# A change to a kernel

A Trainium2 kernel in raw Bass. Each change is traced through the code before it is run; then its result is given, and at the end why.

## The inputs

From the reference program:

~~~python
kernel_name = 'mk_seq_postln_d1_jaxref_r4_ed1e14'
~~~

The reference program's inputs, by name, type and shape:

~~~text
L0_attn_x: float32 [8, 512, 256]
L0_attn_Wqkv: float32 [256, 768]
L0_attn_Wout: float32 [256, 256]
L0_ffn_w1_w: float32 [1024, 256]
L0_ffn_w1_s: float32 [1024]
L0_ffn_w2_w: float32 [1024, 256]
L0_ffn_w2_s: float32 [1024]
L0_ffn_h1_w: float32 [1024, 1024]
L0_ffn_h1_s: float32 [1024]
L0_ffn_h2_w: float32 [1024, 1024]
L0_ffn_h2_s: float32 [1024]
L0_ffn_w3_w: float32 [256, 1024]
L0_ffn_w3_s: float32 [256]
~~~

## The kernel

This version passes the check below. Parts that the changes do not touch are left out, as marked.

~~~python
from contextlib import ExitStack
import numpy as np
import concourse.bass as bass
from concourse import mybir
ALU = mybir.AluOpType
ACT = mybir.ActivationFunctionType
AX = mybir.AxisListType
F32 = mybir.dt.float32
F32R = mybir.dt.float32r
U8 = mybir.dt.uint8
P = 128
NB = 8
TB = 512
NT = TB // P
D = 256
KD = D // P
H = 16
HD = D // H
HALF = HD // 2
# ... lines 20 to 24 left out
GH = 4
NG = H // GH
STEPS = NG * NT
SLOT = 64
PARTS = 3 * HD
H8 = H // 2
# ... lines 31 to 49 left out
LAG_NORM, LAG_TURN, LAG_WEIGH = 2, 3, 4
NPROB = 3
FFN_AT = 24
# ... lines 53 to 66 left out
RAW_STEP = (7, 12, 17) + tuple(FFN_AT + (4 * j - 6) // 3 for j in range(NRING, SLOTS))
STEP_END = FFN_AT + 16 * NB + 1
# ... lines 69 to 75 left out
OPENS = (0, 2, 3, 5)
# ... lines 77 to 95 left out
def gelu_order():
    order = {}
    for K in range(-4, TILES * PAIRS):
        p, kappa = divmod(K, TILES)
        for name, kk in raw_gelus(kappa):
            pair = p + 1 if kappa >= 24 else p
            if pair < PAIRS:
                order[pair, name, kk] = len(order)
    return order
GELU_NO = gelu_order()
def att_block(T, step):
    b, r = divmod(T - step, STEPS)
    return b if r == 0 and 0 <= b < NB else None
def split_block(T):
    b = att_block(T, SPLIT_X)
    return 2 if T == SPLIT_2 else b if b is not None and b > 2 else None
def proj_block(T, step):
    if att_block(T + 1, step) == NB - 1:
# ... lines 114 to 119 stand in the diff
    uses = []
    for kind, steps in (("A", QK_A), ("B", QK_B), ("V", V_STEP), ("P", PROJ_STEP), ("N", TURN_STEP)):
        for n, step in enumerate(steps):
            b = (proj_block if kind == "P" else att_block)(T, step)
            if b is not None and (b > 0 or step >= 0) and ((kind, n) in EARLY and (kind, b) != ("P", NB - 1)) == early:
                uses.append((kind, b, n))
    return uses
def misc_order():
    order = []
    for T in range(FFN_AT + 16 * NB):
        order += misc_uses(T, True) + misc_uses(T, False)
    return order
# ... lines 132 to 135 left out
def unit_of(idx):
    if idx < GLU_UNITS:
        return ("U" if idx % 4 >= 2 else "G"), 2 * (idx // 4) + idx % 2
    return "H", idx - GLU_UNITS
def slot_units(j):
    return 4 * (j + 1) if j < 4 else GLU_UNITS + j - 3
def wait_count(eng, sem, count):
    if count > 0:
        eng.wait_ge(sem, count)
def build(nc, x, xT, wqkv, wout, wffn, wh2, w3, s1, s2, sh1, sh2, s3, cos, sin, lower, upper, bias, ident, out):
    x_v = x.rearrange("(b t p) d -> b p t d", b=NB, t=NT)
    out_v = out.rearrange("(b t p) d -> b p t d", b=NB, t=NT)
    with ExitStack() as ctx:
# ... lines 149 to 153 left out
        x1_d = scratch("x1_d", (NB, P, NT, D))
# ... lines 155 to 159 left out
        def sb(name, shape, dt=F32, at=None):
            size = int(np.prod(shape[1:])) * (1 if dt == U8 else 4)
            if at is None:
                at = cursor[0]
                cursor[0] += (size + 31) // 32 * 32
            return nc.alloc_sbuf_tensor_at(name, shape, dt, offset=at)
        def bank(name):
            return ctx.enter_context(nc.psum_tensor(name, [P, 512], F32))
        def sem(name):
            return ctx.enter_context(nc.semaphore(name))
# ... lines 170 to 203 left out
        v_s = [sb(f"v_s{i}", [P, NT, H, HD, 2]) for i in range(2)]
        merged_s = [sb(f"merged_s{i}", [P, GH, P]) for i in range(2)]
        prob = [sb(f"prob{i}", [P, GH, P]) for i in range(NPROB)]
        probT = [sb(f"probT{j}", [P, GH, 2 * P]) for j in range(NT)]
        low = [sb(f"low{i}", [P, GH]) for i in range(2)]
        total = [sb(f"total{i}", [P, GH]) for i in range(2)]
        inv = [sb(f"inv{i}", [P, GH]) for i in range(2)]
        head_hi = [sb(f"head_hi{i}", [P, TB], F32R) for i in range(2)]
        head_lo = [sb(f"head_lo{i}", [P, TB], F32R) for i in range(2)]
        attT_hi, attT_lo = sb("attT_hi", [P, KD, TB], F32R), sb("attT_lo", [P, KD, TB], F32R)
        wo_hi, wo_lo = sb("wo_hi", [P, KD, D], F32R), sb("wo_lo", [P, KD, D], F32R)
        x_s = sb("x_s", [P, NT, D])
        bias_s = sb("bias_s", [P, P])
        take_s, lower_s, upper_s = (sb(n, [P, P], U8) for n in ("take_s", "lower_s", "upper_s"))
        a_end = cursor[0]
        assert a_end <= nc.sbuf_usable_end, a_end
        cursor[0] = zone_h0
        wq_f = sb("wq_f", [P, KD, 3 * D])
        wo_f = sb("wo_f", [P, KD, D])
# ... lines 223 to 228 stand in the diff
        cursor[0] = zone_q
        op_hi, op_lo = [], []
        def operand_slot(i):
            op_hi.append(sb(f"op_hi{i}", [P, QK, TB], F32R))
            op_lo.append(sb(f"op_lo{i}", [P, QK, TB], F32R))
        for i in range(2):
            operand_slot(i)
        wc_hi_lo, wc_raw = [], []
        for i in range(NW):
            wc_raw.append(sb(f"wc_raw{i}", [P, TB], at=cursor[0] + 4 * TB))
            wc_hi_lo.append(sb(f"wc{i}", [P, 2, TB], F32R))
# ... lines 240 to 252 left out
        x1_s = sb("x1_s", [P, NT, D])
        y_s = sb("y_s", [P, NT, D])
# ... lines 255 to 259 left out
        ps_probT, ps_head, ps_misc = banks[5], banks[6], banks[7]
        ps_first = {("A", 0): banks[0], ("B", 0): banks[1], ("A", 1): banks[2], ("B", 1): banks[6],
                    ("V", 0): banks[7], ("V", 1): banks[5]}
        ps_tile = (banks[7], banks[0], banks[1], banks[2])
        ps_y = (banks[3:5], banks[5:7])
        ps_half = (ps_tile[QK - 1], ps_y[0][0])
        N_CONST = 9
        const_in, const_set, zero_set = sem("const_in"), sem("const_set"), sem("zero_set")
        turns_in, x0_in, x0_hi, x0_split = sem("turns_in"), [sem("x00_in"), sem("x01_in")], sem("x0_hi"), sem("x0_split")
        wattn_in = [sem("wq0_in"), sem("wq1_in"), sem("wo_in")]
        wattn_hi, wattn_split = sem("wattn_hi"), sem("wattn_split")
        xT_in, xT_hi_ready, xT_ready = sem("xT_in"), sem("xT_hi_ready"), sem("xT_ready")
        x_in = sem("x_in")
        first_done, misc_done = sem("first_done"), sem("misc_done")
        rope_read, rope_sum, qk_high, qk_low = sem("rope_read"), sem("rope_sum"), sem("qk_high"), sem("qk_low")
# ... lines 275 to 280 stand in the diff
        inv_ready, prob_ready = sem("inv_ready"), sem("prob_ready")
        head_hi_ready, att_in = sem("head_hi_ready"), [sem("att_in0"), sem("att_in1")]
        res_read = sem("res_read")
        stats_ready, mean_ready, rstd_step, rstd_ready = (
            sem("stats_ready"), sem("mean_ready"), sem("rstd_step"), sem("rstd_ready"))
        x1_ready, x1_out = sem("x1_ready"), sem("x1_out")
        bx_hi_ready, bx_ready = sem("bx_hi_ready"), sem("bx_ready")
        w_in = [sem(f"w_in{i}") for i in range(NRING)]
        w_hi_ready, w_split = sem("w_hi_ready"), sem("w_split")
        w_out = [sem(f"w_out{i}") for i in range(NRING)]
        ffn_done, tanh_ready, silu_ready, gate_ready = (
            sem("ffn_done"), sem("tanh_ready"), sem("silu_ready"), sem("gate_ready"))
# ... lines 293 to 316 left out
        def move_whole(eng, g, r):
            for j in range(2):
                at, lo = HALF * (GH * g + r + 2 * j), SLOT * r
                for qk in range(2):
                    eng.dma_start(qk_s[g][lo:lo + HD, qk, j].bitcast(F32),
# ... lines 322 to 330 left out
        def _(sp):
# ... lines 332 to 357 left out
            def load_qk(b, hg):
                g, hf = 4 * b + hg, hg // 2
                sp.wait_ge(qk_out, QK_STORES * halves_made(b, hf))
                wait_count(sp, score_done, 8 * (g - 2))
                for qk in range(2):
                    for r in range(2):
                        h0 = qk * H8 + 4 * (hg % 2) + r
# ... lines 365 to 378 left out
            def move_heads(b, hg):
                g = NG * b + hg
# ... lines 381 to 383 left out
                rows = slice(64 * (hg % 2), 64 * (hg % 2) + 64)
                for dst, src in ((attT_hi, head_hi), (attT_lo, head_lo)):
                    sp.dma_start(dst[rows, hg // 2, :].bitcast(F32),
# ... lines 387 to 415 left out
            def load_raws(K):
                p, kappa = divmod(K, TILES)
# ... lines 418 to 421 left out
            def load_w(c):
                p, t = divmod(c, TILES)
                o, m = divmod(t, QK)
# ... lines 425 to 461 left out
            for T in range(STEP_END):
# ... lines 463 to 475 left out
                for hg in range(NG):
                    b = att_block(T, HEAD_STEP[hg])
                    if b is not None:
                        move_heads(b, hg)
                if T == 2:
                    load_qk(0, 2)
                for hg in range(NG):
                    b = att_block(T, QK_LOAD[hg])
                    if b is not None and (b > 0 or hg == 3):
                        load_qk(b, hg)
# ... lines 486 to 503 left out
                if T == W3_STEP:
                    sp.wait_ge(head_done, STEPS * NB)
# ... lines 506 to 530 left out
            for G in range(TILES * PAIRS):
                p, t = divmod(G, TILES)
# ... lines 533 to 548 left out
        def _(pe):
            def passes(w_h, w_l, a_h, a_l):
                return (w_h, a_h), (w_h, a_l), (w_l, a_h)
            def project_qk(acc, hf, second, kc):
                at = 2 * P * hf + P * second
                for n, (w, a) in enumerate(passes(wq_hi[:, kc, at:at + P], wq_lo[:, kc, at:at + P],
                                                  xT_hi[:, kc, :], xT_lo[:, kc, :])):
                    mm = pe.matmul(acc[:, :], w, a, start=(kc == 0 and n == 0), stop=(kc == KD - 1 and n == 2))
                return mm
            def project_v(acc, pair, kc):
                for u in range(2):
                    t = slice((2 * pair + u) * P, (2 * pair + u + 1) * P)
                    for n, (w, a) in enumerate(passes(wq_hi[:, kc, 2 * D:3 * D], wq_lo[:, kc, 2 * D:3 * D],
                                                      xT_hi[:, kc, t], xT_lo[:, kc, t])):
                        mm = pe.matmul(acc[:, u * D:(u + 1) * D], a, w, start=(kc == 0 and u == 0 and n == 0),
                                       stop=(kc == KD - 1 and n == 2), skip_group_check=True)
                return mm
            def project_out(acc, pair):
                for u in range(2):
                    t = slice((2 * pair + u) * P, (2 * pair + u + 1) * P)
                    for kc in range(KD):
                        for n, (w, a) in enumerate(passes(wo_hi[:, kc, :], wo_lo[:, kc, :],
                                                          attT_hi[:, kc, t], attT_lo[:, kc, t])):
                            mm = pe.matmul(acc[:, u * D:(u + 1) * D], a, w,
                                           start=(u == 0 and kc == 0 and n == 0),
                                           stop=(kc == KD - 1 and n == 2), skip_group_check=True)
                return mm
            def misc_free(no):
                if no == 0:
                    pe.wait_ge(v_ready, 2)
# ... lines 579 to 582 left out
                elif kind == "V":
                    pe.wait_ge(v_ready, 2 * b + n + 1)
# ... lines 585 to 588 left out
            def misc(kind, b, n):
# ... lines 590 to 593 left out
                if kind in "AB":
                    pe.wait_ge(xT_ready, b)
                    for kc in range(KD):
                        mm = project_qk(ps_misc, n, kind == "B", kc)
                elif kind == "V":
                    pe.wait_ge(xT_ready, b)
                    for kc in range(KD):
                        mm = project_v(ps_misc, n, kc)
                elif kind == "P":
                    for i in range(2):
                        pe.wait_ge(att_in[i], 32 * KD * (b + 1))
                    if acc is ps_score[0]:
                        pe.wait_ge(merged, 2 * STEPS * NB)
                    mm = project_out(acc, n)
                else:
                    pe.wait_ge(x1_ready, 2 * b + 2)
                    for t in range(NT):
                        mm = pe.transpose(acc[:, t * P:(t + 1) * P], x_s[:, t, n * P:(n + 1) * P], ident_s[:, :])
                mm.then_inc(misc_done, 1)
            def scores(T):
                b, s = divmod(T, STEPS)
                g, i = T // NT, s % NT
# ... lines 616 to 619 left out
                for j in range(2):
                    for r in range(2):
                        if j == 0:
                            wait_count(pe, merged, 2 * (T - 1) + r + 1)
                        lo = SLOT * r
                        rows = slice(lo, lo + (HD if g < WHOLE else PARTS))
                        q, k = src[rows, 0, j, i * P:(i + 1) * P], src[rows, 1, j, k0:k0 + 2 * P]
                        if g < WHOLE:
                            q, k = q.bitcast(F32), k.bitcast(F32)
                        mm = pe.matmul(ps_score[r][:, j * 2 * P:(j + 1) * 2 * P], q, k, start=True, stop=True)
                        if j == 1:
                            mm.then_inc(score_done, 1)
            def prob_transpose(T):
                pe.wait_ge(prob_ready, T + 1)
                if T == 0:
# ... lines 635 to 640 stand in the diff
            def weigh(b, hg, j):
                if j == 0:
                    pe.wait_ge(v_ready, 2 * b + 2)
                    if b == 0 and hg == 0:
                        pe.wait_ge(rope_read, 4)
# ... lines 646 to 651 stand in the diff
                                   probT[j][:, c, 0:n], start=(j == 0), stop=(j == NT - 1),
                                   skip_group_check=True)
                mm.then_inc(head_done, 1)
            def weigh_behind(T):
                b, s = divmod(T, STEPS)
                i = s % NT
                if T + LAG_WEIGH < FFN_AT:
                    tiles = ((), (0,), (1,), (2, 3))[i]
                else:
# ... lines 661 to 666 stand in the diff
                if idx < 3 and b == 0:
                    pe.wait_ge(rope_read, 4)
                    return
                if idx < 3:
                    pe.wait_ge(h1_ready, KH * (b - 1) + 5 + idx + 1)
                    return
                kind, m = unit_of(idx - 3)
                read = {"G": silu_ready, "U": gate_ready, "H": h1_ready}[kind]
                pe.wait_ge(read, KH * b + m + 1)
            def ring_ready(b, j):
                if b == 0:
                    pe.wait_ge(w_split, j + 1)
                else:
                    pe.wait_ge(w_in[j % NRING], w_count(b, j))
            def piece(b, q):
                if q < GLU_UNITS:
                    idx, part, j = q, 0, q // 4
                else:
                    h, part = H_FIRST[q - GLU_UNITS] if q < GLU_UNITS + 8 else divmod(q - GLU_UNITS, 4)
# ... lines 686 to 693 left out
                for u in range(2):
# ... lines 695 to 705 left out
                    for n, (w, a) in enumerate(passes(hi[:, at:at + P], lo[:, at:at + P], a_h, a_l)):
                        mm = pe.matmul(acc[:, :], w, a, start=(first and n == 0), stop=(last and n == 2))
                if q < GLU_UNITS or part == 3:
                    mm.then_inc(ffn_done, 1)
# ... lines 710 to 712 left out
            zeros = probT[NT - 1][:].rearrange("p c n -> p (c n)")
            pe.wait_ge(zero_set, 1)
# ... lines 715 to 719 left out
            pe.wait_ge(x0_split, 2)
            pe.wait_ge(wattn_split, 2)
            for second, kind in enumerate("AB"):
                project_qk(ps_first[kind, 0], 0, second, 1).then_inc(first_done, 1)
            project_qk(ps_first["A", 1], 1, 0, 1).then_inc(first_done, 1)
            for kc in range(KD):
                mm = project_qk(ps_first["B", 1], 1, 1, kc)
            mm.then_inc(first_done, 1)
            pe.wait_ge(wattn_split, 3)
            for pair in range(2):
                for kc in range(KD):
# ... lines 731 to 737 stand in the diff
                scores(T)
                uses = misc_uses(T, True) + misc_uses(T, False)
                last = [use for use in uses if (use[0], use[2]) in RAMP_LAST]
                for use in uses:
                    if use not in last:
                        misc(*use)
                if not uses or T == FFN_AT - 1:
                    warm(ps_ffn[2], wq_hi[:, 0, 0:P], wq_hi[:, 1, 0:TB],
                         WARM_WHOLE if T < WHOLE * NT else WARM_STEP)
                if T >= LAG_TURN:
                    prob_transpose(T - LAG_TURN)
# ... lines 749 to 752 left out
            for T in range(FFN_AT):
                attention_step(T)
            for T in range(FFN_AT, STEP_END):
                if T < STEPS * NB:
                    scores(T)
                b, f = divmod(T - FFN_AT, STEPS)
                if T < STEPS * NB + LAG_WEIGH:
                    weigh_behind(T - LAG_WEIGH)
                if T < STEPS * NB + LAG_TURN:
                    prob_transpose(T - LAG_TURN)
# ... lines 763 to 775 left out
            def third(U):
                p, u = divmod(U, ROWS)
                b, m = 2 * p + (u >= KH), u if u < KH else (QK + u - KH if u < KH + QK else u - KH - QK)
                pe.wait_ge(h2_split, U + 1)
                for t in range(NT):
# ... lines 781 to 785 left out
                    for n, (w, a) in enumerate(passes(w3_hi[:, m, :], w3_lo[:, m, :],
                                                      h2_hi[U % NH2][:, tok], h2_lo[U % NH2][:, tok])):
                        mm = pe.matmul(ps_y[b % 2][t // 2][:, (t % 2) * D:(t % 2 + 1) * D], a, w,
                                       start=(u % KH == 0 and t % 2 == 0 and n == 0),
                                       stop=(u % KH == KH - 1 and n == 2), skip_group_check=True)
                    if u % KH == KH - 1 and t % 2 == 1:
                        mm.then_inc(y_done, 1)
# ... lines 793 to 809 left out
            def halved_tile(G):
                p, t = divmod(G, TILES)
# ... lines 812 to 817 left out
                for half in range(2):
                    tok = HALVES[half]
                    for kk in range(QK):
                        at = slice(kk * P, (kk + 1) * P)
                        for n, (wt, a) in enumerate(passes(w[:, 0, at], w[:, 1, at],
                                                           op_hi[(PRODUCTS * p + o) % NOP][:, kk, tok],
                                                           op_lo[(PRODUCTS * p + o) % NOP][:, kk, tok])):
                            mm = pe.matmul(ps_half[half][:, tok], wt, a, start=(o == 5 and kk == 0 and n == 0),
                                           stop=(kk == QK - 1 and n == 2), skip_group_check=True)
                    if o == 6 and half == 0:
                        mm.then_inc(h2_mm, 1)
                        third(ROWS * PAIRS - 4)
                        third(ROWS * PAIRS - 3)
                mm.then_inc(h2_mm, 1)
            def tile(G):
                p, t = divmod(G, TILES)
                o, m = divmod(t, QK)
# ... lines 835 to 841 left out
                for kk in range(QK):
# ... lines 843 to 845 left out
                    for n, (wt, a) in enumerate(passes(w[:, 0, at], w[:, 1, at],
                                                       op_hi[O % NOP][:, kk, :], op_lo[O % NOP][:, kk, :])):
                        mm = pe.matmul(ps_tile[m][:, :], wt, a, start=(o in OPENS and kk == 0 and n == 0),
                                       stop=(kk == QK - 1 and n == 2), skip_group_check=True)
                mm.then_inc(h2_mm, 1)
            pe.wait_ge(head_read, NG * NB)
            pe.wait_ge(mask_done, STEPS * NB)
            pe.wait_ge(merged, 2 * STEPS * NB)
# ... lines 854 to 866 left out
        def _(act):
            def stage_v(b, pair, src):
                wait_count(act, head_done, STEPS * (b - 1))
                dst = v_s[b % 2][:, 2 * pair:2 * pair + 2].rearrange("p t h d x -> p (t h d) x")
                act.activation(dst[:, :, 0], src[:, :], ACT.Copy).then_inc(v_ready, 1)
            def qk_top(b, hf):
# ... lines 873 to 875 left out
                act.activation(dst[:], rope_p[:], ACT.Copy).then_inc(qk_high, 1)
            def copy_scores(T):
                for r in range(2):
                    act.wait_ge(score_done, 2 * T + r + 1)
                    wait_count(act, exp_done, T - 1)
                    act.activation(merged_s[T % 2][:, r::2, :],
                                   ps_score[r][:, :].rearrange("p (h n) -> p h n", h=2)[:, :, P:2 * P],
                                   ACT.Copy).then_inc(copied, 1)
            def exponentials(T):
                act.wait_ge(low_ready, T + 1)
                wait_count(act, probT_done, T - NPROB + 1)
                wait_count(act, inv_ready, T - 1)
                for c in range(GH):
                    a = act.activation(prob[T % NPROB][:, c, :], merged_s[T % 2][:, c, :], ACT.Exp,
# ... lines 890 to 895 stand in the diff
                wait_count(act, att_in[g % 2], 32 * (g // 2))
                act.activation(head_hi[g % 2][:, :], ps_head[:, :], ACT.Copy).then_inc(head_hi_ready, 1)
            def bx_top(b, kc):
                act.wait_ge(misc_done, MISC_NO["N", b, kc] + 1)
                wait_count(act, ffn_done, UNITS * (b - 1) + GLU_UNITS)
                act.activation(bx_hi[:, kc, :], misc_bank("N", b, kc)[:, :], ACT.Copy).then_inc(bx_hi_ready, 1)
            def gate_tanh(b, m):
                act.wait_ge(ffn_done, UNITS * b + glu_unit(m, 0) + 1)
                wait_count(act, gate_ready, KH * b + m - 1)
                act.activation(silu_s[m % 2][:], ps_ffn[glu_unit(m, 0) % 3][:, :], ACT.Tanh,
                               scale=s1_half[:, m:m + 1]).then_inc(tanh_ready, 1)
            def h0_top(b, m):
# ... lines 908 to 913 stand in the diff
                act.activation(h0_hi[:, m, :], h0_s[m % 2][:], ACT.Copy).then_inc(h0_hi_ready, 1)
            def h1_copy(b, m):
                idx = GLU_UNITS + m
                act.wait_ge(ffn_done, UNITS * b + idx + 1)
                if m < 2:
                    act.wait_ge(h0_split, KH * (b + 1))
                else:
                    act.wait_ge(h1_out[m % 2], 16 * (KH // 2 * b + m // 2))
                act.activation(h1_s[m % 2][:], ps_ffn[idx % 3][:, :], ACT.Copy).then_inc(h1_ready, 1)
            def weight_top(j):
                act.wait_ge(w_in[j % NRING], w_count(0, j))
                act.activation(ring_hi[j % NRING][:], ring_raw[j % NRING][:], ACT.Copy).then_inc(w_hi_ready, 1)
# ... lines 926 to 931 left out
            def raw_gelus_of(K):
                p, kappa = divmod(K, TILES)
# ... lines 934 to 937 left out
            def operand_top(K):
                p, kappa = divmod(K, TILES)
                o, kk = divmod(kappa, QK)
# ... lines 941 to 951 left out
                act.activation(op_hi[O % NOP][:, kk, :], source[o][:, kk, :], ACT.Copy).then_inc(op_high, 1)
            def w_top(c):
                act.wait_ge(wc_in[c % NW], 16 * (c // NW + 1))
                act.activation(wc_hi_lo[c % NW][:, 0, :], wc_raw[c % NW][:], ACT.Copy).then_inc(wc_hi, 1)
            def tile_read(G):
                p, t = divmod(G, TILES)
                m = t % QK
                act.wait_ge(h2_mm, G + 1)
                if t < QK:
                    act.activation(u2[:, m, :], ps_tile[m][:, :], ACT.Copy).then_inc(p1_ready, 1)
# ... lines 962 to 967 left out
            def h2_top(U):
                act.wait_ge(h2_ready, U + 1)
                wait_count(act, w3_done, U - NH2 + 1)
                act.activation(h2_hi[U % NH2][:], h2_s[U % NH2][:], ACT.Copy).then_inc(h2_hi_ready, 1)
            def sum_gelu(U):
                p, u = divmod(U, ROWS)
                m = u if u < KH else (QK + u - KH if u < KH + QK else u - KH - QK)
                if U == ROWS * PAIRS - 1:
                    for half in range(2):
# ... lines 977 to 982 left out
                        act.activation(h2_hi[U % NH2][:, tok], h2_s[U % NH2][:, tok], ACT.Copy).then_inc(h2_hi_ready, 1)
# ... lines 984 to 989 left out
            act.activation(wq_hi[:, 0], wq_f[:, 0], ACT.Copy).then_inc(wattn_hi, 1)
            for kc in range(KD):
                act.wait_ge(x0_in[kc], 16)
                act.activation(xT_hi[:, kc], xT_raw[:, kc], ACT.Copy).then_inc(x0_hi, 1)
            act.wait_ge(wattn_in[1], 16)
            for cols in (slice(0, 2 * D), slice(2 * D, 3 * D)):
                act.activation(wq_hi[:, 1, cols], wq_f[:, 1, cols], ACT.Copy).then_inc(wattn_hi, 1)
# ... lines 997 to 1003 left out
            for T in range(STEP_END):
                f = (T - FFN_AT) % STEPS
# ... lines 1006 to 1010 left out
                if a is not None and a > 0:
                    bx_top(a, 1)
                if b is not None:
                    for m in SILU_EARLY.get(f, ()):
                        gate_tanh(b, m)
                for n in range(2):
                    a = att_block(T, V_STEP[n] + 1)
                    if a is not None and a > 0:
                        act.wait_ge(misc_done, MISC_NO["V", a, n] + 1)
                        stage_v(a, n, ps_misc)
                if T < STEPS * NB and T % NT:
# ... lines 1022 to 1027 stand in the diff
                a = att_block(T, TURN_STEP[0])
                if a is not None:
                    bx_top(a, 0)
                    if a == 0:
                        bx_top(a, 1)
                for hg in range(NG):
                    a = att_block(T, HEAD_STEP[hg])
                    if a is not None:
                        head_top(a, hg)
                for m in range(KH):
                    done = ffn_block(T, H1_STEP[m])
                    if done is not None:
# ... lines 1040 to 1047 left out
                if T == WO_STEP:
                    act.wait_ge(wattn_in[2], 16)
                    act.activation(wo_hi[:], wo_f[:], ACT.Copy).then_inc(wattn_hi, 1)
# ... lines 1051 to 1053 left out
                if T == W3_SPLIT:
                    act.wait_ge(w3_scaled, 1)
                    act.activation(w3_hi[:], w3_raw[:], ACT.Copy).then_inc(w3_high, 1)
# ... lines 1057 to 1074 left out
        def _(dve):
# ... lines 1076 to 1091 left out
                        rope_second(ps_misc)
            def merge(T):
                for r in range(2):
                    dst = merged_s[T % 2][:, r::2, :]
                    src = ps_score[r][:, :].rearrange("p (h n) -> p h n", h=2)[:, :, 0:P]
                    if T % NT == 0:
                        dve.wait_ge(score_done, 2 * T + r + 1)
                        wait_count(dve, exp_done, T - 1)
                        dve.tensor_tensor(dst, src, bias_s[:].unsqueeze(1).broadcast_to([P, 2, P]),
                                          ALU.add).then_inc(merged, 1)
                    else:
                        dve.wait_ge(copied, 2 * (T - T // NT - 1) + r + 1)
# ... lines 1104 to 1112 stand in the diff
                turned = ps_probT[:, :].rearrange("p (c n) -> p c n", c=GH)
                dve.wait_ge(probT_done, T + 1)
# ... lines 1115 to 1121 stand in the diff
            def inverse(T):
                dve.wait_ge(exp_done, T + 1)
                wait_count(dve, prob_ready, T - 1)
                dve.reciprocal(inv[T % 2][:], total[T % 2][:]).then_inc(inv_ready, 1)
            def head_low(b, hg):
                g = NG * b + hg
                dve.wait_ge(head_hi_ready, g + 1)
                dve.tensor_tensor(head_lo[g % 2][:, :], ps_head[:, :], head_hi[g % 2][:, :].bitcast(F32),
                                  ALU.subtract).then_inc(head_read, 1)
            def residual(b, pair):
                dve.wait_ge(misc_done, MISC_NO["P", b, pair] + 1)
                if pair == 0:
                    dve.wait_ge(x_in, 16 * (b + 1))
                r = x_s[:, 2 * pair:2 * pair + 2, :]
                dve.tensor_tensor(r, misc_bank("P", b, pair)[:, :].rearrange("p (t d) -> p t d", t=2), r,
                                  ALU.add).then_inc(res_read, 1)
# ... lines 1138 to 1146 left out
            def normed(src, mv, pair, b, rstd_sem, ready):
                dve.wait_ge(rstd_sem, 2 * b + pair + 1)
                for u in range(2):
                    t = 2 * pair + u
                    op = dve.tensor_scalar(src[:, t, :], src[:, t, :], mv[:, t, 0:1], rstd[:, t:t + 1],
                                           ALU.subtract, ALU.mult)
                op.then_inc(ready, 1)
            def bx_low(b, kc):
                dve.wait_ge(bx_hi_ready, KD * b + kc + 1)
                dve.tensor_tensor(bx_lo[:, kc, :], misc_bank("N", b, kc)[:, :], bx_hi[:, kc, :].bitcast(F32),
                                  ALU.subtract).then_inc(bx_ready, 1)
# ... lines 1158 to 1173 left out
            def weight_bottom(j):
                dve.wait_ge(w_hi_ready, j + 1)
                dve.tensor_tensor(ring_lo[j % NRING][:], ring_raw[j % NRING][:], ring_hi[j % NRING][:].bitcast(F32),
                                  ALU.subtract).then_inc(w_split, 1)
            def operand_bottom(K):
                p, kappa = divmod(K, TILES)
                o, kk = divmod(kappa, QK)
                O = PRODUCTS * p + o
                dve.wait_ge(op_high, K + 1)
                dve.tensor_tensor(op_lo[O % NOP][:, kk, :], source[o][:, kk, :], op_hi[O % NOP][:, kk, :].bitcast(F32),
                                  ALU.subtract).then_inc(op_split, 1)
            def sum_t1(K):
                p, kappa = divmod(K, TILES)
# ... lines 1187 to 1189 left out
                dve.tensor_tensor(r2[:, kk, :], r2[:, kk, :], r0[:, kk, :], ALU.subtract).then_inc(t1_ready, 1)
            dve.wait_ge(wattn_hi, 1)
            dve.tensor_tensor(wq_lo[:, 0], wq_f[:, 0], wq_hi[:, 0].bitcast(F32), ALU.subtract).then_inc(wattn_split, 1)
            for kc in range(KD):
                dve.wait_ge(x0_hi, kc + 1)
                dve.tensor_tensor(xT_lo[:, kc], xT_raw[:, kc], xT_hi[:, kc].bitcast(F32),
                                  ALU.subtract).then_inc(x0_split, 1)
            for part, cols in enumerate((slice(0, 2 * D), slice(2 * D, 3 * D))):
                dve.wait_ge(wattn_hi, part + 2)
                dve.tensor_tensor(wq_lo[:, 1, cols], wq_f[:, 1, cols], wq_hi[:, 1, cols].bitcast(F32),
                                  ALU.subtract).then_inc(wattn_split, 1)
            dve.wait_ge(turns_in, 32)
            def first_rotate(hf, dst):
# ... lines 1203 to 1210 left out
                dve.tensor_tensor(rope_p[:, 1, :], second[:, :], cos_s[:], ALU.mult).then_inc(rope_read, 1)
                dve.wait_ge(rope_read, 2 * hf + 2)
                dve.tensor_tensor(dst[:, 0, :], rope_p[:, 0, :], rope_q[:, 0, :], ALU.subtract)
                dve.tensor_tensor(dst[:, 1, :], rope_p[:, 1, :], rope_q[:, 1, :], ALU.add).then_inc(rope_sum, 1)
            first_rotate(0, half0)
            first_rotate(1, rope_p)
            dve.wait_ge(const_in, 16 * N_CONST)
            dve.tensor_scalar(take_s[:], bias_s[:], 1.0, None, ALU.is_gt)
            dve.tensor_scalar(lower_s[:], lower_f[:], 0.5, None, ALU.is_gt)
            dve.tensor_scalar(upper_s[:], upper_f[:], 0.5, None, ALU.is_gt).then_inc(const_set, 1)
            dve.memset(neg_half[:], -0.5).then_inc(const_set, 1)
            dve.tensor_scalar(s1_half[:], s1_s[:], 0.5, None, ALU.mult).then_inc(const_set, 1)
# ... lines 1223 to 1229 stand in the diff
                if LAG_NORM <= T < STEPS * NB + LAG_NORM:
                    inverse(T - LAG_NORM)
                if b is not None:
                    for m in GATE_EARLY.get(f, ()):
                        gating(b, m)
                a = proj_block(T, PROJ_STEP[1] + 1)
                if a is not None:
                    residual(a, 1)
                a = att_block(T, TURN_STEP[1] + 1)
                if a is not None and a > 0:
                    bx_low(a, 1)
                if b is not None:
                    for m in SILU_EARLY.get(f, ()):
                        swish(b, m)
                if T >= FFN_AT:
                    rotations(T)
                if T < STEPS * NB:
                    merge(T)
                if T < FFN_AT - 1:
# ... lines 1249 to 1254 stand in the diff
                a = proj_block(T, PROJ_STEP[0] + 1)
                if a is not None:
                    normed(x_s, meanvar, 0, a, rstd_ready, x1_ready)
                a = att_block(T, TURN_STEP[0])
                if a is not None:
                    bx_low(a, 0)
                    if a == 0:
                        bx_low(a, 1)
                if T == FFN_AT - 1:
                    rotations(T)
                for hg in range(NG):
                    a = att_block(T, HEAD_STEP[hg])
                    if a is not None:
                        head_low(a, hg)
# ... lines 1269 to 1282 left out
                if T == WO_STEP + 1:
                    dve.wait_ge(wattn_hi, 4)
                    dve.tensor_tensor(wo_lo[:], wo_f[:], wo_hi[:].bitcast(F32), ALU.subtract).then_inc(wattn_split, 1)
# ... lines 1286 to 1292 left out
                if T == W3_SPLIT:
                    dve.wait_ge(w3_high, 1)
                    dve.tensor_tensor(w3_lo[:], w3_raw[:], w3_hi[:].bitcast(F32), ALU.subtract).then_inc(w3_split, 1)
# ... lines 1296 to 1304 left out
            def tile_sum(G):
                p, t = divmod(G, TILES)
                o, m = divmod(t, QK)
# ... lines 1308 to 1339 left out
            def last_bottom(half):
# ... lines 1341 to 1343 left out
                dve.tensor_tensor(h2_lo[U % NH2][:, tok], h2_s[U % NH2][:, tok], h2_hi[U % NH2][:, tok].bitcast(F32),
                                  ALU.subtract).then_inc(h2_split, 1)
            def h2_bottom(U):
                dve.wait_ge(h2_hi_ready, U + 1)
                wait_count(dve, w3_done, U - NH2 + 1)
                dve.tensor_tensor(h2_lo[U % NH2][:], h2_s[U % NH2][:], h2_hi[U % NH2][:].bitcast(F32),
                                  ALU.subtract).then_inc(h2_split, 1)
            units = {TILES * p + tile_of(u): ROWS * p + u for p in range(PAIRS) for u in range(ROWS)}
            for G in range(TILES * PAIRS + 2):
                p, t = divmod(G, TILES)
# ... lines 1354 to 1375 left out
        def _(pool):
            def rotate(b, hf):
                n = 2 * b + hf
                pool.wait_ge(rope_read, 2 * n + 2)
                pool.tensor_tensor(rope_p[:, 0, :], rope_p[:, 0, :], rope_q[:, 0, :], ALU.subtract)
                pool.tensor_tensor(rope_p[:, 1, :], rope_p[:, 1, :], rope_q[:, 1, :], ALU.add).then_inc(rope_sum, 1)
            def qk_bottom(b, hf):
# ... lines 1383 to 1386 left out
                pool.tensor_tensor(lo[:], rope_p[:], hi[:].bitcast(F32), ALU.subtract).then_inc(qk_low, 1)
            def x_bottom(b):
                pool.wait_ge(xT_hi_ready, b)
                pool.tensor_tensor(xT_lo[:], xT_raw[:], xT_hi[:].bitcast(F32), ALU.subtract).then_inc(xT_ready, 1)
            def h0_bottom(b, m):
                pool.wait_ge(h0_hi_ready, KH * b + m + 1)
                pool.tensor_tensor(h0_lo[:, m, :], h0_s[m % 2][:], h0_hi[:, m, :].bitcast(F32),
                                   ALU.subtract).then_inc(h0_split, 1)
            def weight_bottom(j):
                pool.wait_ge(w_hi_ready, j + 1)
                pool.tensor_tensor(ring_lo[j % NRING][:], ring_raw[j % NRING][:], ring_hi[j % NRING][:].bitcast(F32),
                                   ALU.subtract).then_inc(w_split, 1)
# ... lines 1399 to 1406 left out
                pool.tensor_tensor(y, v, neg_half[:, ab], ALU.pow).then_inc(step, 1)
                pool.wait_ge(step, n + 2)
                pool.tensor_tensor(t, y, y, ALU.mult).then_inc(step, 1)
                pool.wait_ge(step, n + 3)
                pool.tensor_tensor(t, t, v, ALU.mult).then_inc(step, 1)
                pool.wait_ge(step, n + 4)
                pool.nop(nofuse=True)
                pool.tensor_scalar(t, t, -0.5, 1.5, ALU.mult, ALU.add).then_inc(step, 1)
                pool.wait_ge(step, n + 5)
                pool.tensor_tensor(r, y, t, ALU.mult).then_inc(ready, 1)
            def normalise(T):
                pool.wait_ge(inv_ready, T + 1)
# ... lines 1419 to 1424 stand in the diff
                                   ALU.mult).then_inc(w3_scaled, 1)
            def sums_of_weights(m, part):
                a11, a12, a21, a22 = wa[m][:, 0:TB], wa[m][:, TB:2 * TB], wb[m][:, 0:TB], wb[m][:, TB:2 * TB]
                if part == 0:
                    pool.wait_ge(wa_in[m], 32)
                    pool.tensor_tensor(a22, a21, a22, ALU.add).then_inc(s_step, 1)
                    pool.wait_ge(s_step, 4 * m + 1)
                    pool.tensor_tensor(a21, a11, a21, ALU.subtract).then_inc(s_step, 1)
                else:
                    pool.wait_ge(s_step, 4 * m + 2)
                    pool.tensor_tensor(a11, a22, a11, ALU.subtract).then_inc(s_step, 1)
                    pool.wait_ge(s_step, 4 * m + 3)
                    pool.tensor_tensor(a12, a12, a11, ALU.subtract).then_inc(s_step, 1)
            def operand_sums(K):
                p, kappa = divmod(K, TILES)
                if 4 <= kappa < 8:
# ... lines 1441 to 1443 left out
                    pool.tensor_tensor(r4[:, kk, :], r3[:, kk, :], r2[:, kk, :], ALU.subtract).then_inc(t3_ready, 1)
                if 5 <= kappa < 9:
                    kk = kappa - 5
                    pool.wait_ge(t1_ready, QK * p + kk + 1)
                    pool.wait_ge(op_split, TILES * p + kk + 1)
                    pool.tensor_tensor(r0[:, kk, :], r3[:, kk, :], r2[:, kk, :], ALU.subtract).then_inc(t2_ready, 1)
                if 12 <= kappa < 16:
                    kk = kappa - 12
                    pool.wait_ge(t2_ready, QK * p + kk + 1)
                    pool.wait_ge(op_split, TILES * p + QK + kk + 1)
                    pool.tensor_tensor(r1[:, kk, :], r1[:, kk, :], r0[:, kk, :], ALU.subtract).then_inc(n4_ready, 1)
            def w_bottom(c):
                pool.wait_ge(wc_hi, c + 1)
                pool.tensor_tensor(wc_hi_lo[c % NW][:, 1, :], wc_raw[c % NW][:],
                                   wc_hi_lo[c % NW][:, 0, :].bitcast(F32), ALU.subtract).then_inc(wc_split, 1)
            for pt in probT[::-1]:
# ... lines 1460 to 1471 stand in the diff
                        rotate(a, hf)
                a = proj_block(T, PROJ_STEP[0])
                if a is not None:
                    inverse_deviation(a, 0, meanvar, mean_ready, rstd_step, rstd_ready)
                a = proj_block(T, PROJ_STEP[1] + 1)
                if a is not None:
                    inverse_deviation(a, 1, meanvar, mean_ready, rstd_step, rstd_ready)
                if b is not None:
                    for m in HIGH_STEP.get(f, ()):
                        h0_bottom(b, m)
                for hf in range(2):
                    a = att_block(T, QK_B[hf] + 2)
# ... lines 1484 to 1503 left out
            for G in range(TILES * PAIRS):
                p, t = divmod(G, TILES)
# ... lines 1506 to 1515 left out
def constants():
    theta = (1.0 / 10000.0 ** (np.arange(HALF, dtype=np.float32) / HALF)).astype(np.float32)
    freqs = np.arange(TB, dtype=np.float32)[:, None] * theta[None, :]
    scale = np.array([-1.0 / np.sqrt(HD), 1.0], np.float32)[:, None, None, None]
# ... lines 1520 to 1564 left out
~~~

## The check

Each version is built for the chip and then run in the instruction-level simulator with its race detector on. The run must end, and the outputs must be finite and agree with the reference within bounds. A version can fail by a data race, a semaphore race, a deadlock, NaN or inf, wrong values, a read of memory that it has not written, or a refusal by the build. The simulator fills memory that was never written with NaN and refuses most reads of bytes that still belong to an earlier tile.

## Change 1, to the kernel above

~~~diff
--- before.py
+++ after.py
@@ -114,6 +114,9 @@
         return NB - 1
     b = att_block(T, step)
     return b if b != NB - 1 else None
+def plain_count(T):
+    T = min(T, STEPS - 1)
+    return T - T // NT
 def ffn_block(T, step=0):
     return att_block(T, FFN_AT + step)
 def misc_uses(T, early):
@@ -223,6 +226,8 @@
         lower_f, upper_f = sb("lower_f", [P, P]), sb("upper_f", [P, P])
         half1_hi, half1_lo = sb("half1_hi", [P, 2, TB], F32R), sb("half1_lo", [P, 2, TB], F32R)
         half0 = sb("half0", [P, 2, TB])
+        vdiff = sb("vdiff", [P, NT - 1, H, HD, 2])
+        pair_min = [sb(f"pair_min{i}", [P, GH, P // 2]) for i in range(2)]
         assert cursor[0] <= zone_h0_end
         cursor[0] = zone_q
         wa, wb = ([sb(f"{n}{m}", [P, HID]) for m in range(QK)] for n in ("wa", "wb"))
@@ -275,6 +280,8 @@
         qk_out = sem("qk_out")
         qk_in = [sem(f"qk_in{i}") for i in range(NQK)]
         v_ready = sem("v_ready")
+        pair_ready, plain_done, vdiff_ready = sem("pair_ready"), sem("plain_done"), sem("vdiff_ready")
+        upper_clear = sem("upper_clear")
         score_done, copied, merged, low_ready = sem("score_done"), sem("copied"), sem("merged"), sem("low_ready")
         exp_done, probT_done, mask_done = sem("exp_done"), sem("probT_done"), sem("mask_done")
         head_done, head_read = sem("head_done"), sem("head_read")
@@ -635,6 +642,8 @@
                     pe.wait_ge(v_ready, 2)
                 else:
                     pe.wait_ge(mask_done, T)
+                    if T <= STEPS:
+                        wait_count(pe, plain_done, plain_count(T - 1))
                 for c in range(GH):
                     mm = pe.transpose(ps_probT[:, c * P:(c + 1) * P], prob[T % NPROB][:, c, :], ident_s[:, :])
                 mm.then_inc(probT_done, 1)
@@ -646,6 +655,19 @@
                     else:
                         pe.wait_ge(head_read, NG * b + hg)
                 n = 2 * P if j < NT - 1 else P
+                if b == 0 and j > 0:
+                    pe.wait_ge(vdiff_ready, 1)
+                    for c in range(GH):
+                        mm = pe.matmul(ps_head[32 * c:32 * c + 32, j * P:(j + 1) * P],
+                                       vdiff[:, j - 1, hg * GH + c].rearrange("p d x -> p (d x)"),
+                                       probT[j][:, c, 0:P], start=False, stop=(j == NT - 1), skip_group_check=True)
+                    if j < NT - 1:
+                        for c in range(GH):
+                            mm = pe.matmul(ps_head[32 * c:32 * c + 32, (j + 1) * P:(j + 2) * P],
+                                           v_s[0][:, j, hg * GH + c].rearrange("p d x -> p (d x)"),
+                                           probT[j][:, c, P:2 * P], start=False, stop=False, skip_group_check=True)
+                    mm.then_inc(head_done, 1)
+                    return
                 for c in range(GH):
                     mm = pe.matmul(ps_head[32 * c:32 * c + 32, j * P:j * P + n],
                                    v_s[b % 2][:, j, hg * GH + c].rearrange("p d x -> p (d x)"),
@@ -661,6 +683,8 @@
                     tiles = range(NT) if i == NT - 1 else ()
                 if tiles:
                     pe.wait_ge(mask_done, T + 1)
+                    if b == 0:
+                        wait_count(pe, plain_done, plain_count(T))
                 for j in tiles:
                     weigh(b, s // NT, j)
             def bank_free(b, idx):
@@ -731,7 +755,7 @@
                     mm = project_v(ps_first["V", pair], pair, kc)
                 mm.then_inc(first_done, 1)
             pe.wait_ge(const_in, 16 * N_CONST)
-            pe.wait_ge(zero_set, 6)
+            pe.wait_ge(zero_set, 7)
             warm(ps_score[0], wq_hi[:, 0, 0:P], wq_hi[:, 1, 0:TB], WARM_FIRST)
             pe.wait_ge(rope_read, 4)
             def attention_step(T):
@@ -890,6 +914,12 @@
                                        bias=low[T % 2][:, c:c + 1], scale=-1.0,
                                        accum_out=total[T % 2][:, c:c + 1])
                 a.then_inc(exp_done, 1)
+            def plain(T):
+                g, i = divmod(T, NT)
+                act.wait_ge(probT_done, T + 1)
+                wait_count(act, head_done, NT * (g - 1) + i)
+                act.activation(probT[i - 1][:, :, P:2 * P], ps_probT[:, :].rearrange("p (c n) -> p c n", c=GH),
+                               ACT.Copy).then_inc(plain_done, 1)
             def head_top(b, hg):
                 g = NG * b + hg
                 act.wait_ge(head_done, NT * (g + 1))
@@ -908,6 +938,8 @@
                 act.wait_ge(gate_ready, KH * b + m + 1)
                 if b == 0:
                     act.wait_ge(qk_out, QK_STORES)
+                    act.wait_ge(head_done, STEPS)
+                    act.wait_ge(low_ready, FFN_AT)
                     for g in range(WHOLE):
                         act.wait_ge(qk_in[g], qk_count(g))
                 wait_count(act, ffn_done, UNITS * b)
@@ -1022,6 +1054,8 @@
                     copy_scores(T)
                 if 1 <= T < STEPS * NB + 1:
                     exponentials(T - 1)
+                if LAG_TURN <= T < STEPS + LAG_TURN and (T - LAG_TURN) % NT:
+                    plain(T - LAG_TURN)
                 for m in HIGH_STEP.get(f, ()):
                     if b is not None:
                         h0_top(b, m)
@@ -1104,9 +1138,14 @@
                         dve.nop(nofuse=True)
                         dve.copy_predicated(dst, take_s[:].unsqueeze(1).broadcast_to([P, 2, P]),
                                             src).then_inc(merged, 1)
-                dve.wait_ge(merged, 2 * T + 2)
+                if T >= FFN_AT:
+                    dve.wait_ge(merged, 2 * T + 2)
+                    wait_count(dve, exp_done, T - 1)
+                    dve.tensor_reduce(low[T % 2][:], merged_s[T % 2][:], AX.X, ALU.min).then_inc(low_ready, 1)
+            def lowest(T):
+                dve.wait_ge(pair_ready, T + 1)
                 wait_count(dve, exp_done, T - 1)
-                dve.tensor_reduce(low[T % 2][:], merged_s[T % 2][:], AX.X, ALU.min).then_inc(low_ready, 1)
+                dve.tensor_reduce(low[T % 2][:], pair_min[T % 2][:], AX.X, ALU.min).then_inc(low_ready, 1)
             def masks(T):
                 b, s = divmod(T, STEPS)
                 g, i = T // NT, s % NT
@@ -1115,7 +1154,9 @@
                 wait_count(dve, head_done, NT * (g - 1) + i + 1)
                 dve.nop(nofuse=True)
                 op = dve.copy_predicated(probT[i][:, :, 0:P], lower_s[:].unsqueeze(1).broadcast_to([P, GH, P]), turned)
-                if i > 0:
+                if i > 0 and b > 0:
+                    if b == 1 and s < NT:
+                        dve.wait_ge(upper_clear, i)
                     op = dve.copy_predicated(probT[i - 1][:, :, P:2 * P],
                                              upper_s[:].unsqueeze(1).broadcast_to([P, GH, P]), turned)
                 op.then_inc(mask_done, 1)
@@ -1223,7 +1264,7 @@
             dve.wait_ge(const_set, 3)
             dve.tensor_tensor(s12_half[:], s1_half[:], s2_s[:], ALU.mult).then_inc(const_set, 1)
             dve.wait_ge(const_set, 4)
-            dve.wait_ge(zero_set, 6)
+            dve.wait_ge(zero_set, 7)
             for T in range(STEP_END):
                 f = (T - FFN_AT) % STEPS
                 b = ffn_block(T, f)
@@ -1249,6 +1290,8 @@
                     rotations(T)
                 if LAG_TURN <= T < STEPS * NB + LAG_TURN:
                     masks(T - LAG_TURN)
+                if T < FFN_AT:
+                    lowest(T)
                 a = proj_block(T, PROJ_STEP[0])
                 if a is not None:
                     residual(a, 0)
@@ -1419,6 +1462,11 @@
                 p = prob[T % NPROB]
                 pool.tensor_tensor(p[:], p[:], inv[T % 2][:].unsqueeze(2).broadcast_to([P, GH, P]),
                                    ALU.mult).then_inc(prob_ready, 1)
+            def pair_minimum(T):
+                pool.wait_ge(merged, 2 * T + 2)
+                wait_count(pool, low_ready, T - 1)
+                pool.tensor_tensor(pair_min[T % 2][:], merged_s[T % 2][:, :, 0:P // 2], merged_s[T % 2][:, :, P // 2:P],
+                                   ALU.min).then_inc(pair_ready, 1)
             def scale_w3():
                 pool.wait_ge(w3_in, 16)
                 pool.tensor_tensor(w3_raw[:], w3_raw[:], s3_s[:].unsqueeze(1).broadcast_to([P, KH, D]),
@@ -1460,12 +1508,24 @@
                 pool.memset(pt[:], 0.0).then_inc(zero_set, 1)
             for v in v_s:
                 pool.memset(v[:].rearrange("p t h d x -> p (t h d) x")[:, :, 1], 0.0).then_inc(zero_set, 1)
+            pool.memset(vdiff[:].rearrange("p t h d x -> p (t h d) x")[:, :, 1], 0.0).then_inc(zero_set, 1)
             qk_bottom(0, 1)
             for T in range(STEP_END):
                 f = (T - FFN_AT) % STEPS
                 b = ffn_block(T, f)
                 if LAG_NORM <= T < STEPS * NB + LAG_NORM:
                     normalise(T - LAG_NORM)
+                if T < FFN_AT:
+                    pair_minimum(T)
+                if T == 1:
+                    pool.wait_ge(v_ready, 2)
+                    v = v_s[0][:].rearrange("p t h d x -> p t (h d) x")[:, :, :, 0]
+                    pool.tensor_tensor(vdiff[:].rearrange("p t h d x -> p t (h d) x")[:, :, :, 0], v[:, 1:NT], v[:, 0:NT - 1],
+                                       ALU.subtract).then_inc(vdiff_ready, 1)
+                if T in (18, 19, 20):
+                    j = T - 18
+                    pool.wait_ge(head_done, STEPS - NT + j + 1)
+                    pool.memset(probT[j][:, :, P:2 * P], 0.0).then_inc(upper_clear, 1)
                 for hf in range(2):
                     a = att_block(T, QK_B[hf] + 1)
                     if a is not None and a > 0:
~~~

### Trace

1. The diff, hunk by hunk.
   - `plain_count(T)`: a count helper, clamped at STEPS-1.
   - `vdiff` [P,3,16,16,2] and two `pair_min` [P,4,64] are added in zone_h0.
   - Four semaphores are added: `pair_ready`, `plain_done`, `vdiff_ready`, `upper_clear`.
   - `prob_transpose` also waits for `plain_done`.
   - `weigh` gets a block-0 branch for j>0, using `vdiff`, `v_s[0]` and `probT` into `ps_head`.
   - `weigh_behind` waits for `plain_done`.
   - `zero_set` goes from 6 to 7, on PE and DVE.
   - ACT gets `plain(T)`: bank 5 (`ps_probT`) to `probT[i-1][:, :, P:2P]`.
   - `h0_top` gains waits on `head_done` and `low_ready`.
   - DVE: for T<24 the minimum moves to `lowest`, and `masks` drops the upper half for b==0.
   - Pool: `pair_minimum`, one memset and one subtract into `vdiff`, and three clears of `probT`.

2. Space in zone_h0. The growth is 3·16·16·2·4 = 6144 B plus 2·1024 B, 8192 B in all. The printed tensors there are wq_f 6144, wo_f 2048, lower_f and upper_f 1024, half1 8192 and half0 4096, which make 21504; the new total is 29696 B. `zone_h0_end` is in lines left out, so the assert cannot be evaluated. `h0_hi` and `h0_lo` would need 2·KH·2048 B; the index `KH * (b - 1) + 5 + idx + 1` with idx<3 suggests KH=8 and 32768 B. No refusal follows from the printed lines.

3. Arithmetic of block 0. Before, query tile i took v[i]·lower + v[i-1]·upper. Now it takes v[i-1]·all + (v[i]-v[i-1])·lower, equal if the two masks are complements. The mask data lies in `constants`, partly left out, but `copy_predicated` with a single `take_s` chooses one of two tiles for each position, which fits complements. No wrong value is shown.

4. Accumulation bits in `ps_head`. At j=0 the four matmuls have start=True over columns 0:2P, one 32-partition quadrant each. At j=1, `vdiff[0]` adds on P:2P (bits set), then `v_s[0][:, 1]` goes to 2P:3P with start=False (bits clear, so it overwrites). At j=2 the pattern repeats on 2P:3P and 3P:4P. At j=3 `vdiff[2]` adds on 3P:4P and stops. The Trainium skill's PSUM page gives exactly this set/clear behaviour per quadrant and column. `head_done` still rises once per j. This closes.

5. First writes of `vdiff`. The x=1 slots come from the memset (4 probT + 2 v_s + 1 = 7, matching both waits). The x=0 slots come from the Pool subtract after `pool.wait_ge(v_ready, 2)`. PE waits `vdiff_ready` 1. Both Pool instructions use the same partitions. `v_s[0]` is rewritten for b=2 behind `head_done` 16, itself behind `vdiff_ready`. The view is partitions × 3 × 256 at step 2, equal on all operands.

6. `pair_min`. At T=0 and T=1 the `low_ready` waits are skipped on fresh slots. At T=10 Pool waits merged 22 and low_ready 9, so `lowest(8)`, which read slot 0, is done. `merged_s[T%2]` is rewritten at T+2 behind exp_done T+1; that exponential needs low_ready T+1, which needs pair_ready T+1. At T=23 `lowest` runs last; from 24 on the reduce is inside `merge`. `h0_top` waits low_ready 24 and head_done 16 before the zone is overwritten through it. Ordered.

7. `plain` against `weigh`. plain(5) has g=1, i=1 and waits head_done 1: weigh(0,0,0), the reader of `probT[0]`. plain(15) has g=3, i=3 and waits head_done 11, weigh of g=2, j=2. `plain_count(5)` = 5-1 = 4 (tiles 1, 2, 3, 5), correct; `plain_count(15)` = 12. The initial zero memset of `probT` is ordered through PE's zero_set wait and `probT_done`.

8. Clears of the upper halves. At Pool T=18, 19, 20 the waits are head_done 13, 14, 15. `weigh_behind(13)` gives j=0 at PE step 17, `weigh_behind(14)` j=1 at step 18, `weigh_behind(15)` j=2 and 3 at step 19. masks(17), (18), (19) at DVE steps 19, 20, 21 wait upper_clear 1, 2, 3. No cycle, and the stale full probabilities are gone before block 1's predicated copies.

9. Deadlock through the later minimum. `lowest(T)` follows `masks(T-2)`, which needs probT_done T-1, from PE step T after `scores(T)`. That needs Pool's `normalise(T-2)`, which stands before `pair_minimum(T)`. exponentials(T) asks for low_ready T+1 in ACT step T+1. ACT's plain(T-2) waits for the same PE transpose. No circle in the printed lines; some ACT and PE lines are left out.

10. Who reads bank 5 after the transpose? DVE, in `masks(T)`: `dve.wait_ge(probT_done, T + 1)`, then `copy_predicated(probT[i][:, :, 0:P], ..., turned)`, with `turned` covering all 512 columns of `ps_probT` on 128 partitions. ACT, in `plain(T)`: `act.wait_ge(probT_done, T + 1)`, then an activation reading the same `ps_probT[:, :]`. Is one held for the other? `plain_done` is waited for only by PE; ACT's printed `plain` has no wait on `mask_done`, and DVE's has none on `plain_done`.

11. Could an indirect order exist? For T=1, both engines wait probT_done 2. ACT's `head_done` wait is skipped (4·(0-1)+1 = -3), DVE's too (-2). ACT arrives after exponentials(2), DVE after merge(3); the PE transpose releases both. For T=5 ACT's extra wait is head_done 1 and DVE's is 2, both from PE. For T=15 they are 11 and 12. None orders ACT against DVE. The destination ranges `probT[i-1][P:2P]` and `probT[i][0:P]` are disjoint, so only the PSUM source is at stake.

12. Does read against read matter? The Trainium skill's PSUM page says that two different engines on one bank and quadrant at once raise PSUM_COLLISION, ScalarE read with VectorE read included, and that the readers mostly get wrong data. Each access streams 512 elements per partition from an instant released by one semaphore, so overlap is very likely for many of the 12 tiles. The older pairs are ordered: `merge` waits `copied` before reading the bank that ACT read, and `head_low` waits `head_hi_ready`.

13. Weighing. Counts, slots, clears and accumulation bits hold. The fault is the unordered pair of bank-5 readers, met first at T=1. As SBUF bytes nothing conflicts, so the forecast depends on the check treating two simultaneous readers of a bank as a conflict, as the chip does. The likeliest result is a PSUM bank conflict between `plain(1)` and `masks(1)`; if read pairs are tolerated, the version should pass.

Verdict before the run: it fails with a data race (chance of passing: 45 in 100).

### Result

The version was refused by the build.

~~~text
AssertionError: tensor_tensor on nc.gpsimd: min with in0 dt.float32, in1 dt.float32 and out dt.float32 has no Pool-engine datapath: with a floating-point out the Pool engine runs only pow, or add, subtract and mult on floating-point inputs (neuron-cc: NCC_IBIR766 "the Pool engine only supports pow/add/subtract/mult for float TensorTensor", or NCC_IXCG966 / NCC_IXCG083 when in0 is a 32- or 64-bit integer); use nc.vector.tensor_tensor
  line 1622, in kernel: build(nc, out=out, **args)
  line 1418, in build: @block.gpsimd
  line 1519, in _: pair_minimum(T)
  line 1468, in pair_minimum: pool.tensor_tensor(pair_min[T % 2][:], merged_s[T % 2][:, :, 0:P // 2], merged_s[T % 2][:, :, P // 2:P],
~~~

## Trying a fix

The build refuses the tensor_tensor at line 1468, reached from `pair_minimum(T)` at line 1519: `ALU.min` with float32 inputs and output has no Pool datapath, where only pow, add, subtract and mult run. The change set this off by giving the halving of `merged_s` to `pool`. The other printed Pool tensor_tensor lines use only pow, add, subtract or mult. A repair can form `pair_min` on an engine that has min, keep its reader behind `pair_ready` and keep `low_ready` T-1 before a slot is reused. `lowest`, on DVE, is already the consumer, so the operation moves there behind `merged` 2T+2. Steps 10 to 12 also find `plain` and `masks` reading `ps_probT` unordered; their 12 shared tiles get a DVE wait for `plain_done`.

~~~diff
--- before.py
+++ after.py
@@ -1144,4 +1144,8 @@
                     dve.tensor_reduce(low[T % 2][:], merged_s[T % 2][:], AX.X, ALU.min).then_inc(low_ready, 1)
             def lowest(T):
+                dve.wait_ge(merged, 2 * T + 2)
+                wait_count(dve, low_ready, T - 1)
+                dve.tensor_tensor(pair_min[T % 2][:], merged_s[T % 2][:, :, 0:P // 2], merged_s[T % 2][:, :, P // 2:P],
+                                  ALU.min).then_inc(pair_ready, 1)
                 dve.wait_ge(pair_ready, T + 1)
                 wait_count(dve, exp_done, T - 1)
@@ -1153,4 +1157,6 @@
                 dve.wait_ge(probT_done, T + 1)
                 wait_count(dve, head_done, NT * (g - 1) + i + 1)
+                if b == 0 and i > 0:
+                    dve.wait_ge(plain_done, plain_count(T))
                 dve.nop(nofuse=True)
                 op = dve.copy_predicated(probT[i][:, :, 0:P], lower_s[:].unsqueeze(1).broadcast_to([P, GH, P]), turned)
@@ -1463,9 +1469,4 @@
                 pool.tensor_tensor(p[:], p[:], inv[T % 2][:].unsqueeze(2).broadcast_to([P, GH, P]),
                                    ALU.mult).then_inc(prob_ready, 1)
-            def pair_minimum(T):
-                pool.wait_ge(merged, 2 * T + 2)
-                wait_count(pool, low_ready, T - 1)
-                pool.tensor_tensor(pair_min[T % 2][:], merged_s[T % 2][:, :, 0:P // 2], merged_s[T % 2][:, :, P // 2:P],
-                                   ALU.min).then_inc(pair_ready, 1)
             def scale_w3():
                 pool.wait_ge(w3_in, 16)
@@ -1516,6 +1517,4 @@
                 if LAG_NORM <= T < STEPS * NB + LAG_NORM:
                     normalise(T - LAG_NORM)
-                if T < FFN_AT:
-                    pair_minimum(T)
                 if T == 1:
                     pool.wait_ge(v_ready, 2)
~~~

DVE supports the minimum, and the count of `pair_ready` stays one per step through T=23. The reduce still waits for T+1. `masks(T)` now follows `plain(T)`, whose exponential needs `low_ready` T+2, supplied by `lowest(T + 1)` one DVE step earlier, so the printed order has no cycle. Left-out ACT lines and the unseen zone limit remain risks, as do faults that the refusal hid, such as the new accumulation branch. Passing is more likely than not. Chance of passing: 74 in 100.

The patched version passed the check.

The patched version passed the check; it was not run on a chip. The Pool `ALU.min` refusal is cured. The minimum's Pool share is given up: DVE now does both halving and reduce. No run tested the `plain_done` wait alone; a `mask_done` wait in `plain` could order the readers too. The forecast's "needs `low_ready` T+2, supplied by `lowest(T + 1)`" is false: `LAG_TURN` is 3, so T+3 from `lowest(T + 2)`. It is still one DVE step earlier.

## Why change 1 failed

The rule comes from the build's message: the Pool engine has no min for a floating-point `tensor_tensor`. Before the change the whole minimum was a DVE `tensor_reduce` over `merged_s`, so the question never arose. No semaphore value, slot or schedule plays a part in the refusal. The question of two readers of bank 5 did not arise in the printed lines either: both copies out of `ps_probT` stood in `masks`, so DVE was its one printed reader.

On a chip. The build refuses this version, so no program exists and nothing reaches a chip.

The trace in hindsight. Step 6 checked the slots and waits of `pair_min`, and those counts hold, but it never asked whether `ALU.min` is legal for Pool on float32. Step 13 passed over the same question, and both outcomes that it allowed, a bank conflict or a pass, were wrong. The printed code gave a warning: every other printed two-tensor Pool operation is `ALU.add`, `ALU.subtract`, `ALU.mult` or `ALU.pow`, while the printed `ALU.min` stood on `dve`.

Steps 8, 9 and 11 also took the turn lag as 2, though `LAG_TURN` is 3. Step T issues `masks(T-3)` and `plain(T-3)`, so masks(17), (18) and (19) stand at DVE steps 20, 21 and 22. For T=1, ACT arrives after exponentials(3) and DVE after merge(4). The refusal does not depend on this.

Steps 10 to 12 named a second fault, the unordered readers of bank 5. The failing version was never simulated, so no run shows whether the check would report that pair. The patched version orders it: for block 0 and i > 0, `masks(T)` waits for `plain_done` at `plain_count(T)`, so DVE reads after ACT. The PSUM page's rule on two reading engines supports the finding, yet the build comes first.

To carry over. When a change moves an elementwise operation to the Pool engine, check its ALU operation together with its dtypes before its semaphores: per this message, a float-output `tensor_tensor` there may only be pow, or add, subtract or mult on floating-point inputs.
